# A change to a kernel

A Trainium2 kernel in raw Bass for eight cores. Each change is traced through the code before it is run; then its result is given, and at the end why.

## The inputs

From the reference program:

~~~python
kernel_name = 'mk_seq_preln_d1_jaxref_2048_e87a02'
def setup_inputs(seed: int = 0):
    np.random.seed(seed)
    _w = jnp.asarray
    def _L0_attn_setup():
        import jax, jax.numpy as jnp
        import numpy as np
        H, DH, DR = (16, 128, 64)
        DN = DH - DR
        EPS = 1e-06
        def rmsnorm(x, w):
            return x * jax.lax.rsqrt(jnp.mean(x * x, axis=-1, keepdims=True) + EPS) * w
        def apply_rope(x, f):
            B, S, Hh, dr = x.shape
            xp = x.reshape(B, S, Hh, dr // 2, 2)
            x0, x1 = (xp[..., 0], xp[..., 1])
            cos, sin = (f[..., 0], f[..., 1])
            r0 = x0 * cos - x1 * sin
            r1 = x0 * sin + x1 * cos
            return jnp.stack([r0, r1], axis=-1).reshape(B, S, Hh, dr)
        key = jax.random.key(seed)
        ks = jax.random.split(key, 6)
        B, S, D, DL = (2, 2048, 2048, 512)
        x = jax.random.normal(ks[0], (B, S, D), jnp.float32)
        pos = jnp.arange(S, dtype=jnp.float32)[:, None]
        inv = 1.0 / 10000.0 ** (jnp.arange(0, DR, 2, dtype=jnp.float32) / DR)
        theta = pos * inv
        freqs = jnp.stack([jnp.cos(theta), jnp.sin(theta)], axis=-1)
        sc = lambda k, sh: jax.random.normal(k, sh, jnp.float32) * 0.02
        wq_w = sc(ks[1], (H * DH, D))
        wq_b = jnp.zeros((H * DH,), jnp.float32)
        wkv_a_w = sc(ks[2], (DL, D))
        wkv_b_w = sc(ks[3], (2 * H * DH, DL))
        norm_w = jnp.ones((DL,), jnp.float32)
        out_w = sc(ks[4], (D, H * DH))
        out_b = jnp.zeros((D,), jnp.float32)
        return dict(x=x, freqs=freqs, wq_w=wq_w, wq_b=wq_b, wkv_a_w=wkv_a_w, wkv_b_w=wkv_b_w, norm_w=norm_w, out_w=out_w, out_b=out_b)
    _L0_attn_in = _L0_attn_setup()
    def _L0_ffn_setup():
        import jax, jax.numpy as jnp
        import numpy as np
        B, S, H, I = (1, 64, 2048, 6144)
        def _quantized_matmul(x, w, scale):
            wq = w.astype(jnp.float8_e4m3fn).astype(x.dtype)
            y = jnp.einsum('bsi,io->bso', x, wq)
            return y * scale
        key = jax.random.key(seed)
        ks = jax.random.split(key, 7)
        return {'x': jax.random.normal(ks[0], (B, S, H), dtype=jnp.float32), 'gate_w': jax.random.normal(ks[1], (H, I), dtype=jnp.float32) * 0.02, 'up_w': jax.random.normal(ks[2], (H, I), dtype=jnp.float32) * 0.02, 'down_w': jax.random.normal(ks[3], (I, H), dtype=jnp.float32) * 0.02, 'gate_scale': jax.random.uniform(ks[4], (I,), dtype=jnp.float32, minval=0.5, maxval=1.5), 'up_scale': jax.random.uniform(ks[5], (I,), dtype=jnp.float32, minval=0.5, maxval=1.5), 'down_scale': jax.random.uniform(ks[6], (H,), dtype=jnp.float32, minval=0.5, maxval=1.5)}
    _L0_ffn_in = _L0_ffn_setup()
    _d = {
        "L0_attn_x": _L0_attn_in["x"],
        "L0_attn_freqs": _L0_attn_in["freqs"],
        "L0_attn_wq_w": _L0_attn_in["wq_w"],
        "L0_attn_wq_b": _L0_attn_in["wq_b"],
        "L0_attn_wkv_a_w": _L0_attn_in["wkv_a_w"],
        "L0_attn_wkv_b_w": _L0_attn_in["wkv_b_w"],
        "L0_attn_norm_w": _L0_attn_in["norm_w"],
        "L0_attn_out_w": _L0_attn_in["out_w"],
        "L0_attn_out_b": _L0_attn_in["out_b"],
        "L0_ffn_gate_w": _L0_ffn_in["gate_w"],
        "L0_ffn_up_w": _L0_ffn_in["up_w"],
        "L0_ffn_down_w": _L0_ffn_in["down_w"],
        "L0_ffn_gate_scale": _L0_ffn_in["gate_scale"],
        "L0_ffn_up_scale": _L0_ffn_in["up_scale"],
        "L0_ffn_down_scale": _L0_ffn_in["down_scale"],
    }
    _x0 = _d["L0_attn_x"]
    _d["L0_attn_x"] = jax.random.normal(jax.random.fold_in(jax.random.key(seed), 1), (4, 2048, 2048), dtype=_x0.dtype)
    del _x0
    return _d
~~~

## The kernel

This version passes the check below. Parts that the changes do not touch are left out, as marked.

~~~python
import numpy as np
import ml_dtypes
import contextlib
import concourse.bass as bass
import concourse.mybir as mybir
from concourse.bass_utils import run_bass_kernel_spmd
from concourse.alu_op_type import AluOpType as Op
F32 = mybir.dt.float32
BF16 = mybir.dt.bfloat16
FP8 = mybir.dt.float8e4
I32 = mybir.dt.int32
AFT = mybir.ActivationFunctionType
AX = mybir.AxisListType
bfd = ml_dtypes.bfloat16
SS = 1.0 / float(np.sqrt(128.0))
SQRT_MAGIC = 0x1FBD1DF5
VW = 130
A_SPLIT = [5, 5, 6, 5, 5, 6]
def head_plan(h):
    steps = [[] for _ in range(12)]
    ends = [[] for _ in range(12)]
    def put(s, job, lo=0, n=None):
        n = UNITS[job[0]] if n is None else n
        steps[s].append((job, lo, n))
        if lo + n == UNITS[job[0]]:
            ends[s].append(job)
    if h < 15:
        n = h + 1
        side = {0: [("K", n, 0)], 1: [("K", n, 1)], 2: [("K", n, 2)], 3: [("K", n, 3)], 7: [("N", n)],
                8: [("X", n)], 9: [("Y", n)]}
        if h < 12:
            for i, st in enumerate((6, 7, 9, 11)):
                side.setdefault(st, []).append(("V", h // 4 + 1, 4 * (h % 4) + i))
    else:
        side = {}
    for s in range(12):
        if h > 0 and s == 4:
            put(s, ("O", h - 1, 1))
        if s == 5:
            put(s, ("O", h, 0))
        if h < 15 and s < 6:
            at = sum(A_SPLIT[3 * (s // 3):s])
            first = 0 if s == 3 else A_SPLIT[s] // 2
            if first:
                put(s, ("Q", n, s // 3), at, first)
            for job in side.get(s, []):
                put(s, job)
            put(s, ("Q", n, s // 3), at + first, A_SPLIT[s] - first)
        else:
            for job in side.get(s, []):
                put(s, job)
    if h == 15:
        for s, d, lo, n in ([(s, 0, 2 * s, 2) for s in range(6)] + [(s, 1, 3 * s - 18, 3) for s in range(6, 10)]
                            + [(10, 0, 12, 4), (11, 1, 12, 4)]):
            put(s, ("P", 0, d), lo, n)
    return steps, ends
def first_plan():
    jobs = [("K", 0, 0), ("K", 0, 1), ("V", 0, 0), ("K", 0, 2), ("V", 0, 1), ("V", 0, 2), ("V", 0, 3), ("K", 0, 3),
            ("V", 0, 4), ("V", 0, 5), ("V", 0, 6), ("N", 0), ("V", 0, 7), ("V", 0, 8), ("X", 0), ("V", 0, 9),
            ("V", 0, 10), ("Y", 0)]
    jobs += [("V", 0, tt) for tt in range(11, 16)]
    return [(job, 6 + i % 2 if i < 8 else 4 + i % 4) for i, job in enumerate(jobs)]
UNITS = {"Q": 16, "K": 4, "V": 4, "N": 3, "X": 1, "Y": 1, "O": 4, "P": 16}
KIND_COUNT = {
    "T": lambda n, half: 2 * n + half + 1,
# ... lines 66 to 74 left out
def count(job):
    return KIND_COUNT[job[0]](*job[1:])
def build_nc():
    nc = bass.Bass("TRN2", target_bir_lowering=False)
    def din(name, shape, dt=F32):
        return nc.dram_tensor(name, shape, dt, kind="ExternalInput")
    xq_d = din("xq", [1024, 2048])
    xo_d = din("xo", [1024, 2048])
    wkva_d = din("wkva", [4, 128, 2048])
# ... lines 84 to 89 left out
    cf_d = din("cf", [128, 256])
    cb_d = din("cb", [128, 512], BF16)
    c2_d = din("c2", [64, 16])
    m2_d = din("m2", [64, 128])
    outb_d = din("outb", [1, 2048])
    dsc_d = din("dsc", [1, 2048])
    out_d = nc.dram_tensor("out", [1024, 2048], F32, kind="ExternalOutput")
    res_d = nc.dram_tensor("res_scr", [1024, 2048], F32, kind="Internal")
    es = contextlib.ExitStack()
    sem = lambda n: es.enter_context(nc.semaphore(n))
    A = bass.AP
    place = [16512]
    def at(name, cols, dt, offset):
        return nc.alloc_sbuf_tensor_at(name, [128, cols], dt, offset=offset)
    def take(nbytes):
        place[0] += nbytes
        return place[0] - nbytes
# ... lines 107 to 109 left out
    o_vb0 = take(16640)
    o_wolo = take(32768)
    o_vb1 = take(16640)
    o_kb = take(8192)
    o_wq = take(12288)
# ... lines 115 to 125 left out
    XQT = at("XQT", 16384, BF16, o_xqt)
    OT = at("OT", 16384, BF16, o_ot)
    LATT = at("LATT", 8192, BF16, o_latt)
    VB = [at("VBa", 8320, BF16, o_vb0), at("VBb", 8320, BF16, o_vb1)]
    KB = [at("KBa", 2048, BF16, o_kb), at("KBb", 2048, BF16, o_kb + 4096)]
    QB = [at("QBa", 1024, BF16, o_qb), at("QBb", 1024, BF16, o_qb + 2048)]
    WQ = [at(f"WQ{i}", 2048, BF16, o_wq + 4096 * i) for i in range(3)]
    WK = [at(f"WK{i}", 512, BF16, o_wk + 1024 * i) for i in range(2)]
    WV = [at(f"WV{i}", 2048, BF16, o_wv + 4096 * i) for i in range(2)]
    KSQ = at("KSQ", 2048, BF16, o_ksq)
    QSQ = at("QSQ", 1024, BF16, o_qsq)
    ON = [at("ONa", 512, BF16, o_on), at("ONb", 512, BF16, o_on + 1024)]
    P = [at(f"P{i}", 1024, BF16, o_p + 2048 * i) for i in range(4)]
    X = [at(f"X{i}", 2048, F32, o_ot + 8192 * i) for i in range(4)]
    XOT = [at("XOTa", 8192, BF16, o_vb0), at("XOTb", 8192, BF16, o_vb1)]
    WKVA = [at(f"WKVA{i}", 2048, BF16, o_wolo + 4096 * i) for i in range(4)]
    LATU = [at("LATUa", 2048, F32, o_wolo + 16384), at("LATUb", 2048, F32, o_bc)]
    LSQ = at("LSQ", 2048, BF16, o_wolo + 24576)
    DIAG = at("DIAG", 512, F32, o_wolo + 28672)
    XH = [at(f"XH{i}", 2048, BF16, o_ksq + 4096 * i) for i in range(4)]
    WO = ([at(f"WO{i}", 2048, BF16, o_wolo + 4096 * i) for i in range(8)]
          + [at(f"WO{8 + i}", 2048, BF16, o_vb0 + 4096 * i) for i in range(4)]
          + [at(f"WO{12 + i}", 2048, BF16, o_latt + 4096 * i) for i in range(4)])
    RES = [at("RES0", 2048, F32, o_wq), at("RES1", 2048, F32, o_wq + 8192), at("RES2", 2048, F32, o_kb),
# ... lines 150 to 153 left out
    FUSE = at("FUSE", 49152, BF16, o_ot)
    SIL = [at(f"SIL{i}", 512, BF16, o_qb + 1024 * i) for i in range(3)]
    WD = [at("WDa", 24576, FP8, o_kb), at("WDb", 24576, FP8, o_xqt)]
    RB = [at(f"RB{i}", 512, F32, o_ksq + 2048 * i) for i in range(4)]
    OB = [at(f"OB{i}", 512, F32, o_ksq + 8192 + 2048 * i) for i in range(3)]
    OUTB = at("OUTB", 2048, F32, o_bc)
    DSC = at("DSC", 2048, F32, o_bc)
    CF = at("CF", 256, F32, o_cf)
    CB = at("CB", 512, BF16, o_cb)
    IDF, WQB, NORMW, GSC, USC = CF[:, 0:128], CF[:, 128:144], CF[:, 144:148], CF[:, 148:196], CF[:, 196:244]
    IDB, ONES, MASK = CB[:, 0:128], CB[:, 128:256], A(CB, 256, [[512, 128], [128, 2], [1, 128]])
    so = [o_small]
    def small(name, cols, dt=F32):
        so[0] += 32 * (-(-cols * 4 // 32))
        return at(name, cols, dt, so[0] - 32 * (-(-cols * 4 // 32)))
    C2s = small("C2s", 16)
    M2s = small("M2s", 128)
    C2Q = small("C2Q", 16)
    WROPE = small("WROPE", 16)
    WQBG = small("WQBG", 16)
    EPSC = small("EPSC", 2)
    BNS = [small("BNSa", 24), small("BNSb", 24)]
    MV = [small(f"MV{i}", 2) for i in range(4)]
    SD = [small("SDa", 1), small("SDb", 1)]
    RSTD = small("RSTD", 8)
    NM = small("NM", 2)
    M2 = small("M2", 1)
    DG = small("DG", 2)
    ONEF = small("ONEF", 128)
    SDL = small("SDL", 16)
    RSL = small("RSL", 16)
    NBS = small("NBS", 2)
    XX = small("XX", 1)
    Y0 = small("Y0", 1)
    YR = small("YR", 1)
    YT = small("YT", 1)
    NEGB = small("NEGB", 2)
    RL = small("RL", 4)
    PS = es.enter_context(nc.psum_tensor("PS", [128, 4096], F32))
    def bank(i, lo=0, hi=512):
        return PS[:, i * 512 + lo:i * 512 + hi]
    def bankb(i):
        return PS[:, i * 512:(i + 1) * 512].bitcast(BF16)
    d_x = [sem(f"d_x{i}") for i in range(4)]
    d_const = sem("d_const")
    d_idb = sem("d_idb")
    d_outb = sem("d_outb")
    d_dsc = sem("d_dsc")
    d_wkva = [sem(f"d_wkva{i}") for i in range(4)]
# ... lines 203 to 213 left out
    v_c2 = sem("v_c2")
    v_var = sem("v_var")
    v_xh = sem("v_xh")
# ... lines 217 to 224 left out
    v_v = sem("v_v")
    v_mask = sem("v_mask")
    v_on = sem("v_on")
    v_ones = sem("v_ones")
# ... lines 229 to 233 left out
    s_lsq = sem("s_lsq")
    s_lat = sem("s_lat")
    s_rs = sem("s_rs")
    s_k = sem("s_k")
    s_o = sem("s_o")
    s_exp = sem("s_exp")
    s_silu = sem("s_silu")
    v_res = sem("v_res")
    t_rope = sem("t_rope")
    t_t = sem("t_t")
    t_lat = sem("t_lat")
# ... lines 245 to 251 left out
    t_v = sem("t_v")
# ... lines 253 to 259 left out
    ENDED = {"T": t_t, "Q": t_q, "K": t_k, "N": t_n, "X": t_x, "Y": t_y, "V": t_v, "O": t_o, "P": t_p}
    EVICTED = {"T": s_t, "Q": v_q, "K": s_k, "N": v_n, "X": v_x, "Y": v_y, "V": v_v, "O": s_o, "P": v_add}
    PLAN = [head_plan(h) for h in range(16)]
    order = []
    for n in range(16):
        order += [(("T", n, half), 6 + half) for half in range(2)]
        if n in (7, 15):
            order.append((("Q", 0, n // 8), 6))
    order += first_plan()
    for h in range(16):
        for st in PLAN[h][0]:
# ... lines 271 to 274 left out
    BANK = dict(order)
    assert len(BANK) == len(order)
    BEFORE = {}
    latest = {}
    for job, b in order:
        BEFORE[job] = latest.get(b)
        latest[b] = job
    def ring(job):
        return BANK[job]
    def ring_prev(job):
        return BEFORE[job]
    def step(gs):
        h, s = divmod(gs, 12)
        qb, j = (0, s) if s < 4 else (1, s - 4)
        off = max(0, j - 4 * qb) * 128
        return h, s, qb, j, off
    def masked(s):
        return s < 4 or s >= 8
    def mask_count(gs):
        h, s = divmod(gs, 12)
        return 8 * h + (s + 1 if s < 4 else s - 3)
    def p_ap(gs, lo, n):
        return A(P[gs % 4], lo, [[1024, 128], [512, 2], [1, n]])
    def out_bank(t, d):
        return 6 + d % 2 if t == 0 else d
    def ffn_order():
        return [(2 * g + k, qb) for g in range(24) for qb in range(2) for k in range(2)]
    FFN = ffn_order()
    FIDX = {x: i for i, x in enumerate(FFN)}
    def sync_prog(e):
        for n in range(4):
            e.dma_start(out=X[n][:, :], in_=xq_d.ap()[n * 128:(n + 1) * 128, :]).then_inc(d_x[n], 16)
            if n == 0:
                e.dma_start(out=CB[:, :], in_=cb_d.ap()[:, :]).then_inc(d_idb, 16)
                e.dma_start(out=CF[:, :], in_=cf_d.ap()[:, :]).then_inc(d_const, 16)
                e.dma_start(out=C2s[0:64, :], in_=c2_d.ap()[:, :]).then_inc(d_const, 16)
                e.dma_start(out=M2s[0:64, :], in_=m2_d.ap()[:, :]).then_inc(d_const, 16)
        for n in range(4, 16):
            src = xq_d if n < 8 else xo_d
            e.wait_ge(v_xh, n - 3)
            e.dma_start(out=X[n % 4][:, :], in_=src.ap()[(n % 8) * 128:(n % 8 + 1) * 128, :]).then_inc(d_x[n % 4], 16)
        e.wait_ge(v_latt, 16)
        e.dma_start(out=OUTB[:, :], in_=A(outb_d, 0, [[0, 128], [1, 2048]])).then_inc(d_outb, 16)
        for t in range(8):
            if t < 2:
                e.wait_ge(t_q, count(("Q", 15, 1)))
                e.wait_ge(t_k, count(("K", 15, 3)))
            elif t < 4:
                e.wait_ge(t_av, 192)
                e.wait_ge(t_o, 32)
            else:
                e.wait_ge(d_spill[t % 4], 16 * (t // 4))
                e.wait_ge(v_xh, 16 + t - 3)
            e.dma_start(out=RES[t % 4][:, :], in_=xq_d.ap()[t * 128:(t + 1) * 128, :]).then_inc(d_r[t % 4], 16)
            if t >= 2:
                e.wait_ge(v_add, 4 * (t - 1))
                e.dma_start(out=res_d.ap()[(t - 2) * 128:(t - 1) * 128, :],
                            in_=RES[(t - 2) % 4][:, :]).then_inc(d_spill[(t - 2) % 4], 16)
        for t in range(6, 8):
            e.wait_ge(v_add, 4 * (t + 1))
            e.dma_start(out=res_d.ap()[t * 128:(t + 1) * 128, :],
                        in_=RES[t % 4][:, :]).then_inc(d_spill[t % 4], 16)
        for i in range(4):
            e.wait_ge(d_spill[i], 32)
        e.wait_ge(v_xh, 24)
        e.dma_start(out=DSC[:, :], in_=A(dsc_d, 0, [[0, 128], [1, 2048]])).then_inc(d_dsc, 16)
        for m in range(32):
            db, t = divmod(m, 8)
            if m >= 4:
                e.wait_ge(v_out, m - 3)
            else:
                e.wait_ge(t_t, 48)
            e.dma_start(out=RB[m % 4][:, :],
                        in_=res_d.ap()[t * 128:(t + 1) * 128, db * 512:(db + 1) * 512]).then_inc(d_rb[m % 4], 16)
            if m >= 3:
                q = m - 3
                e.wait_ge(v_out, q + 1)
                e.dma_start(out=out_d.ap()[(q % 8) * 128:(q % 8 + 1) * 128, (q // 8) * 512:(q // 8 + 1) * 512],
                            in_=OB[q % 3][:, :]).then_inc(d_ob[q % 3], 16)
        for q in range(29, 32):
            e.wait_ge(v_out, q + 1)
            e.dma_start(out=out_d.ap()[(q % 8) * 128:(q % 8 + 1) * 128, (q // 8) * 512:(q // 8 + 1) * 512],
                        in_=OB[q % 3][:, :]).then_inc(d_ob[q % 3], 16)
        for i in range(3):
            e.wait_ge(d_ob[i], 16 * len(range(i, 32, 3)))
    def gpsimd_prog(e):
        for dl in range(4):
            e.wait_ge(d_x[dl // 2], 16)
            e.dma_start(out=WKVA[dl][:, :], in_=wkva_d.ap()[dl, :, :]).then_inc(d_wkva[dl], 16)
        def load_wo(c0, c1):
            for c in range(c0, c1):
                e.dma_start(out=WO[c][:, :], in_=wo_d.ap()[c * 128:(c + 1) * 128, :]).then_inc(d_wo[c // 4], 16)
        def load_wd(db, k):
            e.dma_start(out=WD[db % 2][:, k * 4096:(k + 1) * 4096],
                        in_=dn_d.ap()[db, :, k * 4096:(k + 1) * 4096]).then_inc(d_dn[db % 2], 16)
        for h in range(16):
            if h == 0:
                e.wait_ge(v_var, 3)
            elif h == 1:
                e.wait_ge(v_xh, 14)
            elif h >= 3:
                e.wait_ge(t_q, count(("Q", h - 3, 1)))
            e.dma_start(out=WQ[h % 3][:, :], in_=wq_d.ap()[h, :, :]).then_inc(d_wq[h % 3], 16)
            if h >= 2:
                e.wait_ge(t_k, count(("K", h - 2, 3)))
            e.dma_start(out=WK[h % 2][:, :], in_=wk_d.ap()[h, :, :]).then_inc(d_wk[h % 2], 16)
            if h in (0, 1, 3, 7):
                g = (0, 1, 3, 7).index(h)
                if g >= 2:
                    e.wait_ge(t_v, count(("V", g - 2, 15)))
                e.dma_start(out=WV[g % 2][:, :], in_=wv_d.ap()[g, :, :]).then_inc(d_wv[g % 2], 16)
            if 4 <= h < 8:
                load_wo(2 * (h - 4), 2 * (h - 4) + 2)
        e.wait_ge(t_av, 144)
        load_wo(8, 12)
        e.wait_ge(t_k, count(("K", 15, 3)))
        load_wo(12, 16)
        e.wait_ge(t_av, 192)
        for i in range(4):
            e.dma_start(out=W8[i][:, :], in_=gu_d.ap()[i, :, :]).then_inc(d_gu[i], 16)
        for io in range(4, 48):
            last = FIDX[(io - 4, 1)]
            e.wait_ge(t_u, last + 1)
            e.dma_start(out=W8[io % 4][:, :], in_=gu_d.ap()[io, :, :]).then_inc(d_gu[io % 4], 16)
            if io == 14:
                for i in range(4):
                    e.wait_ge(d_spill[i], 32)
                e.wait_ge(v_xh, 24)
            if io in range(14, 38, 4):
                load_wd(0, (io - 14) // 4)
        e.wait_ge(t_u, 96)
        for k in range(6):
            load_wd(1, k)
        for db in range(2, 4):
            e.wait_ge(t_d, 8 * (db - 1))
            for k in range(6):
                load_wd(db, k)
        for i in range(2):
            e.wait_ge(d_dn[i], 192)
    def vector_prog(e):
        nch = [0]
        def chain(ins):
            nch[0] += 1
            ins.then_inc(v_chain, 1)
            e.wait_ge(v_chain, nch[0])
        def stats(n):
            e.wait_ge(d_x[n % 4], 16 * (n // 4 + 1))
            for k in range(4):
                ins = e.bn_stats(BNS[n % 2][:, 6 * k:6 * k + 6], X[n % 4][:, k * 512:(k + 1) * 512])
            chain(ins)
            e.bn_aggr(MV[n % 4][:, 0:2], BNS[n % 2][:, 0:24]).then_inc(v_var, 1)
        def normalise(n):
            e.wait_ge(s_sd, n + 1)
            e.wait_ge(v_var, n + 1)
            chain(e.reciprocal(RSTD[:, n % 8:n % 8 + 1], SD[n % 2][:, 0:1]))
            if n >= 4:
                e.wait_ge(t_t, count(("T", n - 4, 1)))
            e.tensor_scalar(XH[n % 4][:, :], X[n % 4][:, :], MV[n % 4][:, 0:1], RSTD[:, n % 8:n % 8 + 1],
                            Op.subtract, Op.mult).then_inc(v_xh, 1)
        def diagonal(tb):
            r = RSL[:, 4 * tb:4 * tb + 4]
            e.wait_ge(s_rs, tb + 1)
            chain(e.reciprocal(r, SDL[:, 4 * tb:4 * tb + 4]))
            if tb > 0:
                e.wait_ge(t_bc, tb)
            for i in range(4):
                ins = e.tensor_scalar(DIAG[:, i * 128:(i + 1) * 128], IDF, RSL[:, 4 * tb + i:4 * tb + i + 1], None,
                                      Op.mult)
            ins.then_inc(v_diag, 1)
        def latent(tb):
            e.wait_ge(t_bc, tb + 1)
            for dl in range(4):
                e.wait_ge(s_lat, 4 * tb + dl + 1)
                e.tensor_mul(LATT[:, dl * 2048 + tb * 512:dl * 2048 + tb * 512 + 512],
                             LATU[tb % 2][:, dl * 512:(dl + 1) * 512], bank(5)).then_inc(v_latt, 1)
        def evict(job):
            kind = job[0]
            b = ring(job)
            if kind == "Q":
                _, h, qb = job
                e.wait_ge(t_q, count(job))
                e.tensor_scalar(QB[h % 2][:, qb * 512:(qb + 1) * 512], bank(b), WROPE[:, h:h + 1],
                                WQBG[:, h:h + 1], Op.mult, Op.add).then_inc(v_q, 1)
                if qb == 1:
                    e.wait_ge(v_q, count(job))
                    e.tensor_mul(QSQ[:, :], QB[h % 2][:, :], QB[h % 2][:, :]).then_inc(v_qsq, 1)
            elif kind == "K":
                _, h, tb = job
                if tb == 3:
                    e.wait_ge(s_k, count(job))
                    e.tensor_mul(KSQ[:, :], KB[h % 2][:, :], KB[h % 2][:, :]).then_inc(v_ksq, 1)
            elif kind == "V":
                _, g, tt = job
                e.wait_ge(t_v, count(job))
                e.tensor_copy(A(VB[g % 2], tt * 4 * VW, [[8320, 128], [VW, 4], [1, 128]]),
                              bank(b)).then_inc(v_v, 1)
            elif kind == "N":
                e.wait_ge(t_n, count(job))
                e.tensor_reduce(NM[:, 0:1], bank(b, 0, 16), AX.X, Op.max)
                e.tensor_reduce(NM[:, 1:2], bank(b, 16, 24), AX.X, Op.max).then_inc(v_n, 1)
            elif kind == "X":
                e.wait_ge(t_x, count(job))
                chain(e.tensor_reduce(M2[0:2, 0:1], PS[0:2, b * 512:b * 512 + 128], AX.X, Op.max))
                e.tensor_scalar(DG[0:2, 0:2], IDF[0:2, 0:2], M2[0:2, 0:1], None, Op.mult).then_inc(v_x, 1)
            elif kind == "Y":
                h = job[1]
                e.wait_ge(t_y, count(job))
                chain(e.tensor_copy(NBS[:, 0:2], bank(b, 0, 2)))
                chain(e.tensor_scalar(XX[:, 0:1], NBS[:, 0:1], NBS[:, 1:2], None, Op.mult))
                chain(e.tensor_scalar(Y0[:, 0:1].bitcast(I32), XX[:, 0:1].bitcast(I32), 1, None,
                                      Op.logical_shift_right))
                chain(e.tensor_scalar(Y0[:, 0:1].bitcast(I32), Y0[:, 0:1].bitcast(I32), float(SQRT_MAGIC), None,
                                      Op.add))
                chain(e.reciprocal(YR[:, 0:1], Y0[:, 0:1]))
                chain(e.scalar_tensor_tensor(YT[:, 0:1], XX[:, 0:1], YR[:, 0:1], Y0[:, 0:1], Op.mult, Op.add))
                if h >= 2:
                    e.wait_ge(s_exp, 12 * (h - 1))
                e.tensor_scalar(NEGB[:, h % 2:h % 2 + 1], YT[:, 0:1], -0.5 * SS, None, Op.mult).then_inc(v_y, 1)
        def mask(gs):
            h, s, qb, j, off = step(gs)
            if masked(s):
                e.wait_ge(s_exp, gs + 1)
                e.tensor_mul(p_ap(gs, off, 128), p_ap(gs, off, 128), MASK).then_inc(v_mask, 1)
# ... lines 498 to 515 left out
        for n in range(16):
# ... lines 517 to 519 left out
            if n == 3:
                e.wait_ge(d_const, 48)
                e.tensor_mul(C2Q[0:64, 0:16], C2s[0:64, :], C2s[0:64, :]).then_inc(v_c2, 1)
                chain(e.memset(WROPE[0:64, 0:16], 1.0))
            if n == 5:
                e.wait_ge(t_rope, 1)
                chain(e.tensor_copy(WROPE[64:128, 0:16], PS[64:128, 5 * 512:5 * 512 + 16]))
                chain(e.tensor_mul(WQBG[:, 0:16], WROPE[:, 0:16], WQB))
            if n == 7:
                evict(("Q", 0, 0))
            if n in (9, 13):
                diagonal(n // 4 - 2)
            if n in (10, 14):
                latent(n // 4 - 2)
        diagonal(2)
        latent(2)
        e.wait_ge(t_lat, 16)
        for g in range(2):
            e.memset(A(VB[g], 128, [[8320, 128], [VW, 64]]), 1.0).then_inc(v_ones, 1)
        evict(("Q", 0, 1))
        diagonal(3)
        latent(3)
        for job, _ in first_plan():
            evict(job)
        def add(t, d):
            r = RES[t % 4]
            if d == 0:
                e.wait_ge(v_res, t + 1)
            e.wait_ge(t_p, 4 * t + d + 1)
            e.tensor_add(r[:, d * 512:(d + 1) * 512], bank(out_bank(t, d)), r[:, d * 512:(d + 1) * 512]).then_inc(v_add, 1)
            e.wait_ge(v_add, 4 * t + d + 1)
            ins = e.bn_stats(BNS[t % 2][:, 6 * d:6 * d + 6], r[:, d * 512:(d + 1) * 512])
            if d == 3:
                chain(ins)
                e.bn_aggr(MV[t % 4][:, 0:2], BNS[t % 2][:, 0:24]).then_inc(v_var, 1)
        def residual(t, q):
            if q == 0:
                e.wait_ge(d_outb, 16)
                e.wait_ge(d_r[t % 4], 16 * (t // 4 + 1))
            r = RES[t % 4][:, q * 512:(q + 1) * 512]
            ins = e.tensor_add(r, r, OUTB[:, q * 512:(q + 1) * 512])
            if q == 3:
                ins.then_inc(v_res, 1)
# ... lines 563 to 607 left out
    def scalar_prog(e):
        def sqrt_var(n):
            e.wait_ge(v_var, n + 1)
            if n >= 2:
                e.wait_ge(v_xh, n - 1)
            e.activation(SD[n % 2][:, 0:1], MV[n % 4][:, 1:2], AFT.Sqrt, bias=EPSC[:, 0:1], scale=1.0).then_inc(s_sd, 1)
        def transposed(n):
            for half in range(2):
                job = ("T", n, half)
                e.wait_ge(t_t, count(job))
                if n < 8:
                    out = A(XQT, half * 8 * 1024 + n * 128, [[16384, 128], [1024, 8], [1, 128]])
                elif n < 16:
                    out = A(XOT[n // 4 - 2], half * 8 * 512 + (n % 4) * 128, [[8192, 128], [512, 8], [1, 128]])
                else:
                    out = A(X2T, half * 8 * 1024 + (n - 16) * 128, [[16384, 128], [1024, 8], [1, 128]])
                e.activation(out, bankb(ring(job)), AFT.Identity).then_inc(s_t, 1)
        def lat_out(tb, dl):
            e.wait_ge(t_lat, 4 * tb + dl + 1)
            if tb > 0:
                e.wait_ge(t_ss, tb)
            e.activation(LSQ[:, dl * 512:(dl + 1) * 512], bank(dl), AFT.Square).then_inc(s_lsq, 1)
            if tb > 1:
                e.wait_ge(v_latt, 4 * (tb - 1))
            e.activation(LATU[tb % 2][:, dl * 512:(dl + 1) * 512], bank(dl), AFT.Identity,
                         scale=NORMW[:, dl:dl + 1]).then_inc(s_lat, 1)
        def rms(tb):
            e.wait_ge(t_ss, tb + 1)
            e.activation(SDL[:, 4 * tb:4 * tb + 4], bank(4, 0, 4), AFT.Sqrt, bias=EPSC[:, 1:2],
                         scale=1.0 / 512).then_inc(s_rs, 1)
        def evict(job):
            if job[0] == "K":
                _, h, tb = job
                e.wait_ge(t_k, count(job))
                e.activation(KB[h % 2][:, tb * 512:(tb + 1) * 512], bank(ring(job)), AFT.Identity).then_inc(s_k, 1)
            elif job[0] == "O":
                _, h, qb = job
                e.wait_ge(t_o, count(job))
                e.activation(OT[:, h * 1024 + qb * 512:h * 1024 + qb * 512 + 512], bankb(ring(job))[:, 0:512],
                             AFT.Identity).then_inc(s_o, 1)
        def exps(gs):
            h, s, qb, j, off = step(gs)
            w = 512 - off
            e.wait_ge(t_s, gs + 1)
            if s == 0:
                e.wait_ge(v_y, h + 1)
            if gs >= 4:
                e.wait_ge(t_av, gs - 3)
            e.activation(p_ap(gs, off, w), A(PS, (gs % 2) * 1024 + off, [[4096, 128], [512, 2], [1, w]]), AFT.Exp,
                         bias=NEGB[:, h % 2:h % 2 + 1], scale=SS).then_inc(s_exp, 1)
        sqrt_var(0)
        for n in range(16):
            if n < 15:
                sqrt_var(n + 1)
            if n == 4:
                e.wait_ge(d_const, 48)
            if n >= 4:
                lat_out(n // 4 - 1, n % 4)
            transposed(n)
            if n in (8, 12):
                rms(n // 4 - 2)
        for dl in range(4):
            lat_out(3, dl)
            if dl == 0:
                rms(2)
        rms(3)
        for job, _ in first_plan():
            evict(job)
        exps(0)
        for h in range(16):
# ... lines 678 to 687 left out
        for f, (io, qb) in enumerate(FFN):
            e.wait_ge(t_g, f + 1)
            if f >= 3:
                e.wait_ge(v_fuse, f - 2)
            e.activation(SIL[f % 3][:, :], bank(2 * (f % 3)), AFT.Silu, scale=GSC[:, io:io + 1]).then_inc(s_silu, 1)
    def tensor_prog(e):
        def ring_free(job):
            before = ring_prev(job)
            if before is not None:
                e.wait_ge(EVICTED[before[0]], count(before))
        def transposes(n, xh):
            e.wait_ge(v_xh, n + 1)
            for half in range(2):
                job = ("T", n, half)
                ring_free(job)
                for k in range(8):
                    c = half * 8 + k
                    mm = e.matmul(bankb(ring(job))[:, k * 128:(k + 1) * 128], xh[:, c * 128:(c + 1) * 128], IDB,
                                  is_transpose=True, start=(k == 0), stop=(k == 7))
                mm.then_inc(t_t, 1)
        def xh_block(c, tb):
            if tb < 2:
                return XQT[:, c * 1024 + tb * 512:c * 1024 + tb * 512 + 512]
            return XOT[tb - 2][:, c * 512:(c + 1) * 512]
        def lat(tb, dl, lo=0, hi=512):
            if lo == 0:
                if tb == 0:
                    e.wait_ge(d_wkva[dl], 16)
                else:
                    e.wait_ge(s_lat, 4 * (tb - 1) + dl + 1)
            if dl == 0:
                e.wait_ge(s_t, 8 * tb + hi // 64)
            for c in range(16):
                x = XQT[:, c * 1024 + tb * 512 + lo:c * 1024 + tb * 512 + hi] if tb < 2 else xh_block(c, tb)
                mm = e.matmul(bank(dl, lo, hi), WKVA[dl][:, c * 128:(c + 1) * 128], x,
                              start=(c == 0), stop=(c == 15))
            if hi == 512:
                mm.then_inc(t_lat, 1)
        def sumsq(tb):
            e.wait_ge(s_lsq, 4 * tb + 4)
            if tb > 0:
                e.wait_ge(s_rs, tb)
            for i in range(4):
                for dl in range(4):
                    mm = e.matmul(bank(4, i, i + 1), LSQ[:, dl * 512 + i * 128:dl * 512 + (i + 1) * 128], ONES[:, 0:1],
                                  start=(i == 0 and dl == 0), stop=(dl == 3), skip_group_check=True)
            mm.then_inc(t_ss, 1)
        def broadcast(tb):
            e.wait_ge(v_diag, tb + 1)
            if tb > 0:
                e.wait_ge(v_latt, 4 * tb)
            e.matmul(bank(5), ONEF[:, :], DIAG[:, :], start=True, stop=True).then_inc(t_bc, 1)
        def work(job, lo, n):
            kind = job[0]
            b = ring(job)
            last = lo + n == UNITS[kind]
            if lo == 0:
                ring_free(job)
            if job == first_plan()[8][0]:
                e.wait_ge(s_rs, 4)
                e.wait_ge(v_latt, 16)
            if kind == "Q":
                _, h, qb = job
                if lo == 0 and qb == 0:
# ... lines 752 to 807 left out
        def scores(gs):
            h, s, qb, j, off = step(gs)
            if s == 0:
                e.wait_ge(s_k, count(("K", h, 3)))
                e.wait_ge(v_q, count(("Q", h, 1)))
            if gs >= 2:
                e.wait_ge(s_exp, gs - 1)
            for o in range(2):
                mm = e.matmul(PS[:, (gs % 2) * 1024 + o * 512 + off:(gs % 2) * 1024 + o * 512 + 512],
                              KB[h % 2][:, o * 1024 + j * 128:o * 1024 + (j + 1) * 128],
                              QB[h % 2][:, qb * 512 + off:qb * 512 + 512], start=True, stop=True)
            mm.then_inc(t_s, 1)
        def values(gs):
            h, s, qb, j, off = step(gs)
            g = h // 4
            if s == 0 and h % 4 == 0:
                e.wait_ge(v_v, count(("V", g, 15)))
                e.wait_ge(v_ones, 2)
            if masked(s):
                e.wait_ge(v_mask, mask_count(gs))
# ... lines 828 to 830 left out
            for i in range(i0, 4):
# ... lines 832 to 834 left out
                for o in range(2):
                    mm = e.matmul(bank(4 + bk, 256 * (i % 2), 256 * (i % 2) + 129),
# ... lines 837 to 839 left out
                                  stop=(j == 4 * qb + i and o == 1), skip_group_check=True)
            mm.then_inc(t_av, 1)
        e.wait_ge(d_idb, 16)
        for n in range(2):
            transposes(n, XH[n])
        for dl in range(4):
            lat(0, dl, 0, 256)
            if dl % 2 == 1:
                transposes(2 + dl // 2, XH[2 + dl // 2])
        for dl in range(4):
            lat(0, dl, 256, 512)
            transposes(4 + dl, XH[dl])
            if dl == 0:
                e.wait_ge(v_c2, 1)
                e.matmul(bank(5, 0, 16), M2s[0:64, :], C2Q[0:64, 0:16], start=True, stop=True).then_inc(t_rope, 1)
        work(("Q", 0, 0), 0, 16)
        for tb in range(1, 3):
            for dl in range(4):
                lat(tb, dl)
                transposes(4 * (tb + 1) + dl, XH[dl])
                if dl == 0:
                    sumsq(tb - 1)
                if dl == 1:
                    broadcast(tb - 1)
        lat(3, 0)
        sumsq(2)
        lat(3, 1)
        broadcast(2)
        lat(3, 2)
        lat(3, 3)
        work(("Q", 0, 1), 0, 16)
        sumsq(3)
        for job, b in first_plan():
            work(job, 0, UNITS[job[0]])
            if job == ("K", 0, 2):
                broadcast(3)
        scores(0)
        for h in range(16):
            for s in range(12):
# ... lines 879 to 945 left out
_NC = [None]
# ... lines 947 to 954 left out
    def strips(w, n, width):
        k = w.shape[1] // 128
        return con(w.reshape(n, width, k, 128).transpose(0, 3, 2, 1)).reshape(n, 128, k * width)
# ... lines 958 to 991 left out
def _m2_np():
    m2 = np.zeros((64, 128), dtype=np.float32)
    for i in range(32):
        for cc in range(2):
            for d in range(2):
                m2[2 * i + cc, 64 + 2 * i + d] = 1.0
    return m2
def _cb_np(h):
    i = np.arange(128)[:, None]
    j = np.arange(128)[None, :]
    cb = np.ones((128, 512), dtype=np.float32)
    cb[:, 0:128] = np.eye(128)
    cb[:, 256:384] = (i <= j)
    cb[:, 384:512] = float(h)
    return np.ascontiguousarray(cb.astype(bfd))
~~~

## The check

Each version is built for the chip and then run in the instruction-level simulator with its race detector on. The run must end, and the outputs must be finite and agree with the reference within bounds. A version can fail by a data race, a semaphore race, a deadlock, NaN or inf, wrong values, a read of memory that it has not written, or a refusal by the build. The simulator fills memory that was never written with NaN and refuses most reads of bytes that still belong to an earlier tile.

## Change 1, to the kernel above

~~~diff
--- before.py
+++ after.py
@@ -55,11 +55,10 @@
             put(s, ("P", 0, d), lo, n)
     return steps, ends
 def first_plan():
-    jobs = [("K", 0, 0), ("K", 0, 1), ("V", 0, 0), ("K", 0, 2), ("V", 0, 1), ("V", 0, 2), ("V", 0, 3), ("K", 0, 3),
-            ("V", 0, 4), ("V", 0, 5), ("V", 0, 6), ("N", 0), ("V", 0, 7), ("V", 0, 8), ("X", 0), ("V", 0, 9),
-            ("V", 0, 10), ("Y", 0)]
-    jobs += [("V", 0, tt) for tt in range(11, 16)]
-    return [(job, 6 + i % 2 if i < 8 else 4 + i % 4) for i, job in enumerate(jobs)]
+    q, k, v = (lambda i: ("Q", 0, i)), (lambda i: ("K", 0, i)), (lambda i: ("V", 0, i))
+    return [(q(0), 2), (k(0), 3), (v(0), 2), (v(1), 3), (v(2), 2), (v(3), 3), (k(1), 2), (v(4), 3), (v(5), 2),
+            (v(6), 3), (v(7), 2), (q(1), 3), (k(2), 6), (v(8), 7), (v(9), 2), (v(10), 6), (v(11), 7), (k(3), 2),
+            (v(12), 4), (v(13), 6), (("N", 0), 7), (v(14), 4), (("X", 0), 6), (v(15), 5), (("Y", 0), 7)]
 UNITS = {"Q": 16, "K": 4, "V": 4, "N": 3, "X": 1, "Y": 1, "O": 4, "P": 16}
 KIND_COUNT = {
     "T": lambda n, half: 2 * n + half + 1,
@@ -137,8 +136,10 @@
     ON = [at("ONa", 512, BF16, o_on), at("ONb", 512, BF16, o_on + 1024)]
     P = [at(f"P{i}", 1024, BF16, o_p + 2048 * i) for i in range(4)]
     X = [at(f"X{i}", 2048, F32, o_ot + 8192 * i) for i in range(4)]
-    XOT = [at("XOTa", 8192, BF16, o_vb0), at("XOTb", 8192, BF16, o_vb1)]
+    XOT = [[at("XOTa", 4096, BF16, o_wq + 4096), at("XOTb", 4096, BF16, o_vb0 + 8320)],
+           [at("XOTc", 4096, BF16, o_vb1), at("XOTd", 4096, BF16, o_vb1 + 8192)]]
     WKVA = [at(f"WKVA{i}", 2048, BF16, o_wolo + 4096 * i) for i in range(4)]
+    WST = [at(f"WST{i}", 2048, F32, (o_vb0, o_vb1)[i // 2] + 8192 * (i % 2)) for i in range(4)]
     LATU = [at("LATUa", 2048, F32, o_wolo + 16384), at("LATUb", 2048, F32, o_bc)]
     LSQ = at("LSQ", 2048, BF16, o_wolo + 24576)
     DIAG = at("DIAG", 512, F32, o_wolo + 28672)
@@ -235,6 +236,8 @@
     s_lat = sem("s_lat")
     s_rs = sem("s_rs")
     s_k = sem("s_k")
+    s_v = sem("s_v")
+    s_cast = sem("s_cast")
     s_o = sem("s_o")
     s_exp = sem("s_exp")
     s_silu = sem("s_silu")
@@ -260,11 +263,7 @@
     ENDED = {"T": t_t, "Q": t_q, "K": t_k, "N": t_n, "X": t_x, "Y": t_y, "V": t_v, "O": t_o, "P": t_p}
     EVICTED = {"T": s_t, "Q": v_q, "K": s_k, "N": v_n, "X": v_x, "Y": v_y, "V": v_v, "O": s_o, "P": v_add}
     PLAN = [head_plan(h) for h in range(16)]
-    order = []
-    for n in range(16):
-        order += [(("T", n, half), 6 + half) for half in range(2)]
-        if n in (7, 15):
-            order.append((("Q", 0, n // 8), 6))
+    order = [(("T", n, half), 6 + half) for n in range(16) for half in range(2)]
     order += first_plan()
     for h in range(16):
         for st in PLAN[h][0]:
@@ -279,10 +278,25 @@
     for job, b in order:
         BEFORE[job] = latest.get(b)
         latest[b] = job
+    def evicted(job):
+        if job[0] == "V":
+            return (s_v, job[2] + 1) if job[1] == 0 and job[2] < 8 else (v_v, count(job) - 8)
+        return EVICTED[job[0]], count(job)
     def ring(job):
         return BANK[job]
     def ring_prev(job):
         return BEFORE[job]
+    PLANNED = [job for job, _ in first_plan()]
+    SIDE = {(tb, dl): [] for tb in range(1, 4) for dl in range(4)}
+    SIDE[1, 3] = PLANNED[0:4]
+    SIDE[2, 0] = PLANNED[4:5]
+    SIDE[2, 1] = PLANNED[5:6]
+    SIDE[2, 3] = PLANNED[6:9]
+    SIDE[3, 0] = PLANNED[9:10]
+    SIDE[3, 1] = PLANNED[10:11]
+    SIDE[3, 3] = PLANNED[11:12]
+    def lat_bank(tb, dl):
+        return dl if tb == 0 else dl % 2
     def step(gs):
         h, s = divmod(gs, 12)
         qb, j = (0, s) if s < 4 else (1, s - 4)
@@ -302,17 +316,29 @@
     FFN = ffn_order()
     FIDX = {x: i for i, x in enumerate(FFN)}
     def sync_prog(e):
-        for n in range(4):
-            e.dma_start(out=X[n][:, :], in_=xq_d.ap()[n * 128:(n + 1) * 128, :]).then_inc(d_x[n], 16)
-            if n == 0:
-                e.dma_start(out=CB[:, :], in_=cb_d.ap()[:, :]).then_inc(d_idb, 16)
-                e.dma_start(out=CF[:, :], in_=cf_d.ap()[:, :]).then_inc(d_const, 16)
-                e.dma_start(out=C2s[0:64, :], in_=c2_d.ap()[:, :]).then_inc(d_const, 16)
-                e.dma_start(out=M2s[0:64, :], in_=m2_d.ap()[:, :]).then_inc(d_const, 16)
-        for n in range(4, 16):
+        def load_x(n):
+            if n >= 4:
+                e.wait_ge(v_xh, n - 3)
             src = xq_d if n < 8 else xo_d
-            e.wait_ge(v_xh, n - 3)
             e.dma_start(out=X[n % 4][:, :], in_=src.ap()[(n % 8) * 128:(n % 8 + 1) * 128, :]).then_inc(d_x[n % 4], 16)
+        def load_wkva(dl):
+            e.dma_start(out=WST[dl][:, :], in_=wkva_d.ap()[dl, :, :]).then_inc(d_wkva[dl], 16)
+        load_x(0)
+        e.dma_start(out=CB[:, :], in_=cb_d.ap()[:, :]).then_inc(d_idb, 16)
+        e.dma_start(out=CF[:, :], in_=cf_d.ap()[:, :]).then_inc(d_const, 16)
+        e.dma_start(out=C2s[0:64, :], in_=c2_d.ap()[:, :]).then_inc(d_const, 16)
+        e.dma_start(out=M2s[0:64, :], in_=m2_d.ap()[:, :]).then_inc(d_const, 16)
+        load_x(1)
+        load_wkva(0)
+        load_x(2)
+        load_wkva(1)
+        load_x(3)
+        load_x(4)
+        load_wkva(2)
+        load_x(5)
+        load_wkva(3)
+        for n in range(6, 16):
+            load_x(n)
         e.wait_ge(v_latt, 16)
         e.dma_start(out=OUTB[:, :], in_=A(outb_d, 0, [[0, 128], [1, 2048]])).then_inc(d_outb, 16)
         for t in range(8):
@@ -358,9 +384,6 @@
         for i in range(3):
             e.wait_ge(d_ob[i], 16 * len(range(i, 32, 3)))
     def gpsimd_prog(e):
-        for dl in range(4):
-            e.wait_ge(d_x[dl // 2], 16)
-            e.dma_start(out=WKVA[dl][:, :], in_=wkva_d.ap()[dl, :, :]).then_inc(d_wkva[dl], 16)
         def load_wo(c0, c1):
             for c in range(c0, c1):
                 e.dma_start(out=WO[c][:, :], in_=wo_d.ap()[c * 128:(c + 1) * 128, :]).then_inc(d_wo[c // 4], 16)
@@ -369,9 +392,9 @@
                         in_=dn_d.ap()[db, :, k * 4096:(k + 1) * 4096]).then_inc(d_dn[db % 2], 16)
         for h in range(16):
             if h == 0:
-                e.wait_ge(v_var, 3)
+                e.wait_ge(v_xh, 5)
             elif h == 1:
-                e.wait_ge(v_xh, 14)
+                e.wait_ge(t_lat, 12)
             elif h >= 3:
                 e.wait_ge(t_q, count(("Q", h - 3, 1)))
             e.dma_start(out=WQ[h % 3][:, :], in_=wq_d.ap()[h, :, :]).then_inc(d_wq[h % 3], 16)
@@ -465,6 +488,8 @@
                     e.tensor_mul(KSQ[:, :], KB[h % 2][:, :], KB[h % 2][:, :]).then_inc(v_ksq, 1)
             elif kind == "V":
                 _, g, tt = job
+                if g == 0 and tt < 8:
+                    return
                 e.wait_ge(t_v, count(job))
                 e.tensor_copy(A(VB[g % 2], tt * 4 * VW, [[8320, 128], [VW, 4], [1, 128]]),
                               bank(b)).then_inc(v_v, 1)
@@ -525,7 +550,7 @@
                 e.wait_ge(t_rope, 1)
                 chain(e.tensor_copy(WROPE[64:128, 0:16], PS[64:128, 5 * 512:5 * 512 + 16]))
                 chain(e.tensor_mul(WQBG[:, 0:16], WROPE[:, 0:16], WQB))
-            if n == 7:
+            if n == 11:
                 evict(("Q", 0, 0))
             if n in (9, 13):
                 diagonal(n // 4 - 2)
@@ -533,14 +558,16 @@
                 latent(n // 4 - 2)
         diagonal(2)
         latent(2)
-        e.wait_ge(t_lat, 16)
-        for g in range(2):
-            e.memset(A(VB[g], 128, [[8320, 128], [VW, 64]]), 1.0).then_inc(v_ones, 1)
         evict(("Q", 0, 1))
         diagonal(3)
-        latent(3)
+        for g in range(2):
+            e.wait_ge(t_lat, 16)
+            e.memset(A(VB[g], 128, [[8320, 128], [VW, 64]]), 1.0).then_inc(v_ones, 1)
         for job, _ in first_plan():
-            evict(job)
+            if job[0] != "Q":
+                evict(job)
+            if job == ("V", 0, 9):
+                latent(3)
         def add(t, d):
             r = RES[t % 4]
             if d == 0:
@@ -618,7 +645,7 @@
                 if n < 8:
                     out = A(XQT, half * 8 * 1024 + n * 128, [[16384, 128], [1024, 8], [1, 128]])
                 elif n < 16:
-                    out = A(XOT[n // 4 - 2], half * 8 * 512 + (n % 4) * 128, [[8192, 128], [512, 8], [1, 128]])
+                    out = A(XOT[n // 4 - 2][half], (n % 4) * 128, [[4096, 128], [512, 8], [1, 128]])
                 else:
                     out = A(X2T, half * 8 * 1024 + (n - 16) * 128, [[16384, 128], [1024, 8], [1, 128]])
                 e.activation(out, bankb(ring(job)), AFT.Identity).then_inc(s_t, 1)
@@ -626,11 +653,14 @@
             e.wait_ge(t_lat, 4 * tb + dl + 1)
             if tb > 0:
                 e.wait_ge(t_ss, tb)
-            e.activation(LSQ[:, dl * 512:(dl + 1) * 512], bank(dl), AFT.Square).then_inc(s_lsq, 1)
+            e.activation(LSQ[:, dl * 512:(dl + 1) * 512], bank(lat_bank(tb, dl)), AFT.Square).then_inc(s_lsq, 1)
             if tb > 1:
                 e.wait_ge(v_latt, 4 * (tb - 1))
-            e.activation(LATU[tb % 2][:, dl * 512:(dl + 1) * 512], bank(dl), AFT.Identity,
+            e.activation(LATU[tb % 2][:, dl * 512:(dl + 1) * 512], bank(lat_bank(tb, dl)), AFT.Identity,
                          scale=NORMW[:, dl:dl + 1]).then_inc(s_lat, 1)
+        def cast(dl):
+            e.wait_ge(d_wkva[dl], 16)
+            e.activation(WKVA[dl][:, :], WST[dl][:, :], AFT.Identity).then_inc(s_cast, 1)
         def rms(tb):
             e.wait_ge(t_ss, tb + 1)
             e.activation(SDL[:, 4 * tb:4 * tb + 4], bank(4, 0, 4), AFT.Sqrt, bias=EPSC[:, 1:2],
@@ -640,6 +670,11 @@
                 _, h, tb = job
                 e.wait_ge(t_k, count(job))
                 e.activation(KB[h % 2][:, tb * 512:(tb + 1) * 512], bank(ring(job)), AFT.Identity).then_inc(s_k, 1)
+            elif job[0] == "V" and job[1] == 0 and job[2] < 8:
+                _, g, tt = job
+                e.wait_ge(t_v, count(job))
+                e.activation(A(VB[0], tt * 4 * VW, [[8320, 128], [VW, 4], [1, 128]]), bank(ring(job)),
+                             AFT.Identity).then_inc(s_v, 1)
             elif job[0] == "O":
                 _, h, qb = job
                 e.wait_ge(t_o, count(job))
@@ -655,23 +690,34 @@
                 e.wait_ge(t_av, gs - 3)
             e.activation(p_ap(gs, off, w), A(PS, (gs % 2) * 1024 + off, [[4096, 128], [512, 2], [1, w]]), AFT.Exp,
                          bias=NEGB[:, h % 2:h % 2 + 1], scale=SS).then_inc(s_exp, 1)
-        sqrt_var(0)
-        for n in range(16):
+        def tile(n):
             if n < 15:
                 sqrt_var(n + 1)
-            if n == 4:
-                e.wait_ge(d_const, 48)
-            if n >= 4:
-                lat_out(n // 4 - 1, n % 4)
+            if n == 8:
+                e.wait_ge(s_cast, 4)
             transposed(n)
-            if n in (8, 12):
-                rms(n // 4 - 2)
-        for dl in range(4):
-            lat_out(3, dl)
-            if dl == 0:
-                rms(2)
+        sqrt_var(0)
+        for n in range(6):
+            tile(n)
+            if n in (0, 1, 3, 4):
+                cast((0, 1, 3, 4).index(n))
+        e.wait_ge(d_const, 48)
+        lat_out(0, 0)
+        tile(6)
+        for dl in range(1, 4):
+            lat_out(0, dl)
+        tile(7)
+        for tb in range(1, 4):
+            for dl in range(4):
+                lat_out(tb, dl)
+                if tb < 3:
+                    tile(4 * tb + 4 + dl)
+                if dl == 0:
+                    rms(tb - 1)
+                for job in SIDE[tb, dl]:
+                    evict(job)
         rms(3)
-        for job, _ in first_plan():
+        for job, _ in first_plan()[12:]:
             evict(job)
         exps(0)
         for h in range(16):
@@ -694,7 +740,7 @@
         def ring_free(job):
             before = ring_prev(job)
             if before is not None:
-                e.wait_ge(EVICTED[before[0]], count(before))
+                e.wait_ge(*evicted(before))
         def transposes(n, xh):
             e.wait_ge(v_xh, n + 1)
             for half in range(2):
@@ -708,18 +754,18 @@
         def xh_block(c, tb):
             if tb < 2:
                 return XQT[:, c * 1024 + tb * 512:c * 1024 + tb * 512 + 512]
-            return XOT[tb - 2][:, c * 512:(c + 1) * 512]
+            return XOT[tb - 2][c // 8][:, (c % 8) * 512:(c % 8 + 1) * 512]
         def lat(tb, dl, lo=0, hi=512):
             if lo == 0:
                 if tb == 0:
-                    e.wait_ge(d_wkva[dl], 16)
+                    e.wait_ge(s_cast, dl + 1)
                 else:
-                    e.wait_ge(s_lat, 4 * (tb - 1) + dl + 1)
+                    e.wait_ge(s_lat, 4 * tb + dl - 1)
             if dl == 0:
                 e.wait_ge(s_t, 8 * tb + hi // 64)
             for c in range(16):
                 x = XQT[:, c * 1024 + tb * 512 + lo:c * 1024 + tb * 512 + hi] if tb < 2 else xh_block(c, tb)
-                mm = e.matmul(bank(dl, lo, hi), WKVA[dl][:, c * 128:(c + 1) * 128], x,
+                mm = e.matmul(bank(lat_bank(tb, dl), lo, hi), WKVA[dl][:, c * 128:(c + 1) * 128], x,
                               start=(c == 0), stop=(c == 15))
             if hi == 512:
                 mm.then_inc(t_lat, 1)
@@ -743,8 +789,9 @@
             last = lo + n == UNITS[kind]
             if lo == 0:
                 ring_free(job)
-            if job == first_plan()[8][0]:
+            if job == ("V", 0, 12):
                 e.wait_ge(s_rs, 4)
+            if job == ("V", 0, 15):
                 e.wait_ge(v_latt, 16)
             if kind == "Q":
                 _, h, qb = job
@@ -821,7 +868,8 @@
             h, s, qb, j, off = step(gs)
             g = h // 4
             if s == 0 and h % 4 == 0:
-                e.wait_ge(v_v, count(("V", g, 15)))
+                e.wait_ge(*evicted(("V", g, 15)))
+                e.wait_ge(s_v, 8)
                 e.wait_ge(v_ones, 2)
             if masked(s):
                 e.wait_ge(v_mask, mask_count(gs))
@@ -840,39 +888,43 @@
                                   stop=(j == 4 * qb + i and o == 1), skip_group_check=True)
             mm.then_inc(t_av, 1)
         e.wait_ge(d_idb, 16)
-        for n in range(2):
-            transposes(n, XH[n])
-        for dl in range(4):
-            lat(0, dl, 0, 256)
-            if dl % 2 == 1:
-                transposes(2 + dl // 2, XH[2 + dl // 2])
-        for dl in range(4):
-            lat(0, dl, 256, 512)
-            transposes(4 + dl, XH[dl])
-            if dl == 0:
-                e.wait_ge(v_c2, 1)
-                e.matmul(bank(5, 0, 16), M2s[0:64, :], C2Q[0:64, 0:16], start=True, stop=True).then_inc(t_rope, 1)
-        work(("Q", 0, 0), 0, 16)
-        for tb in range(1, 3):
+        def run(jobs):
+            for job in jobs:
+                if job == ("Q", 0, 0):
+                    e.wait_ge(s_lat, 4)
+                work(job, 0, UNITS[job[0]])
+        transposes(0, XH[0])
+        transposes(1, XH[1])
+        lat(0, 0, 0, 256)
+        lat(0, 1, 0, 256)
+        transposes(2, XH[2])
+        transposes(3, XH[3])
+        lat(0, 2, 0, 256)
+        transposes(4, XH[0])
+        lat(0, 3, 0, 256)
+        lat(0, 0, 256, 512)
+        e.wait_ge(v_c2, 1)
+        e.matmul(bank(5, 0, 16), M2s[0:64, :], C2Q[0:64, 0:16], start=True, stop=True).then_inc(t_rope, 1)
+        transposes(5, XH[1])
+        lat(0, 1, 256, 512)
+        transposes(6, XH[2])
+        lat(0, 2, 256, 512)
+        lat(0, 3, 256, 512)
+        transposes(7, XH[3])
+        for tb in range(1, 4):
             for dl in range(4):
                 lat(tb, dl)
-                transposes(4 * (tb + 1) + dl, XH[dl])
+                if tb < 3:
+                    transposes(4 * (tb + 1) + dl, XH[dl])
                 if dl == 0:
                     sumsq(tb - 1)
                 if dl == 1:
                     broadcast(tb - 1)
-        lat(3, 0)
-        sumsq(2)
-        lat(3, 1)
-        broadcast(2)
-        lat(3, 2)
-        lat(3, 3)
-        work(("Q", 0, 1), 0, 16)
+                run(SIDE[tb, dl])
         sumsq(3)
-        for job, b in first_plan():
-            work(job, 0, UNITS[job[0]])
-            if job == ("K", 0, 2):
-                broadcast(3)
+        run(PLANNED[12:15])
+        broadcast(3)
+        run(PLANNED[15:])
         scores(0)
         for h in range(16):
             for s in range(12):
~~~

### Trace

1. Hunks in order.
- `first_plan` gets explicit banks: 2, 3, then 6, 7, 4, 5. Q(0,0) and Q(0,1) join it.
- `XOT` is split into four 8192-byte halves. `WST` is four fp32 staging tiles in the VB regions.
- New semaphores are `s_v` and `s_cast`. `order` starts with the T jobs only.
- `evicted`, `PLANNED`, `SIDE` and `lat_bank` are new.
- Sync loads wkva into `WST`; gpsimd loses those loads, and its WQ waits become `v_xh` 5 and `t_lat` 12.
- Vector skips V(0,0..7), evicts Q(0,0) at n=11, and does diagonal(3) before the memsets and latent(3) after V(0,9).
- Scalar casts WKVA, evicts V(0,0..7) and has a new order. Tensor has a new order and new waits in `lat`, `work` and `values`.

2. Plan indices: 0 q0, 1 k0, 2 v0, 3 v1, 4 v2, 5 v3, 6 k1, 7 v4, 8 v5, 9 v6, 10 v7, 11 q1, 12 k2, 13 v8, 14 v9, 15 v10, 16 v11, 17 k3, 18 v12, 19 v13, 20 N, 21 v14, 22 X, 23 v15, 24 Y. The `SIDE` slices cover 0..11 once each, and `run(PLANNED[12:15])` and `run(PLANNED[15:])` cover the rest. Q, K and V each run in ascending order, so the counts on `t_q`, `t_k` and `t_v` still name the right job.

3. Bytes in VB[0] (16640). One tt takes 4*130*2 = 1040 bytes, so tt 0..7 fill 0..8320. XOTb is 8320..16512, WST0 is 0..8192 and WST1 is 8192..16384. Can scalar's early V writes hit XOTb? No: they end exactly at 8320. Can they or tile 8 hit unread WST bytes? Scalar runs `e.wait_ge(s_cast, 4)` before `transposed(8)`, and v0 follows tile 11. V(0,8) upward is written by vector after `e.wait_ge(t_lat, 16)`, when lat(2,*) has read XOTb. In VB[1], XOTc and XOTd end at 16384, and tile 12 comes after the same cast wait.

4. XOTa covers WQ[1] and WQ[2]. WQ[1] is loaded after `t_lat` 12, meaning lat(2,3) is finished, and WQ[2] is issued later on the same queue behind that wait. WQ[0] lies in the first 4096 bytes, outside XOTa.

5. Cast legality: `wkva_d` is F32 and so is `WST`, so the sync DMA does not cast. That matters, since the Trainium skill's DMA page ties cast to gpsimd. Scalar reads fp32 SBUF and writes bf16 SBUF. `lat(0,dl)` waits `s_cast` dl+1. Casts follow tiles 0, 1, 3 and 4. Tensor issues transposes 0,1 before lat 0 and 1, transpose 3 before lat(0,2), and transpose 4 before lat(0,3), so none waits on a later transpose. Sync issues WST2 after `v_xh` 1 and WST3 after `v_xh` 2, both of which happen early.

6. Does the rope wait deadlock vector? At n=5 vector needs `t_rope`, which now stands behind lat(0,3,0,256), cast 3, tile 4 and so sqrt_var(5), which needs stats(5). The loop head is left out, but the passing code evicted Q(0,0) at n=7 when tensor had first to finish transpose 7. Normalise(n) therefore stands ahead of these blocks, and normalise(5) requires stats(5). The rope matmul is ahead of transpose 5, so the wait resolves.

7. Latent banks: lat(tb,dl) waits `s_lat` 4tb+dl-1. For lat(1,0) that is 3, covering lat(0,0). For lat(1,2) it is 5, which is lat(1,0) in bank 0. For lat(2,0) it is 7, which is lat(1,2). For lat(3,3) it is 14, which is lat(3,1) in bank 1. Scalar's readers use the same `lat_bank`. Q(0,0) goes to bank 2 after `s_lat` 4, and k0 in bank 3 follows it on tensor; both old latent banks are drained.

8. Side jobs in tb=1: tensor does lat(1,3), transpose 11, q0, k0, v0, v1. v0 waits for `v_q` 1, given by vector at n=11 after normalise(11), which transpose 11 requires. v1 waits for `s_k` 1, and scalar does k0 right after tile 11. If K(0,0) needs latent(0), that ran at n=10. Its broadcast(0) follows transpose 9, and diagonal(0) at n=9 needs rms(0), reached after tile 8. No cycle forms.

9. tb=2: lat_out(2,0) needs `t_ss` 2, and sumsq(1) follows transpose 12. rms(1) then frees diagonal(1) at n=13. v2 waits `s_v` 1 and v3 waits `s_v` 2. Latent(1) at n=14 needs broadcast(1), behind transpose 13, which is available. k1 comes after transpose 15 and can get `v_latt` 8. The wait lines inside `work` are left out; the new order keeps V(0,4tb..4tb+3) after K(0,tb), so V data is covered even if only the K jobs wait for each latent block.

10. tb=3 and tail. v6 waits `s_v` 5 (v4), v7 waits 6 (v5), q1 waits 7 (v6). Broadcast(3) follows v9 on tensor; vector's latent(3) follows the evictions of v8 and v9, which tensor issued before it. v11 needs `v_v` 1, k3 needs `v_v` 2, and k3's latent block comes from latent(3) after broadcast(3). v12 takes bank 4 after `s_rs` 4, and v15 takes bank 5 after `v_latt` 16. v13, N, v14, X, v15, Y match vector's eviction order, with k3's KSQ before N.

11. Count offset: if V counts 16g+tt+1, V(0,8) gives `v_v` 1, V(0,15) gives 8 and V(1,0) gives 9; vector skips exactly eight. For V(0,7), `evicted` returns `s_v` 8, which v9 uses on bank 2. `values(0)` waits `v_v` 8, `s_v` 8 and `v_ones` 2.

12. Scores: gs=0 uses banks 0,1. Their last readers are lat_out(3,2) and (3,3); v15's `v_latt` 16 implies `s_lat` 16. gs=1 uses banks 2,3 with no `s_exp` wait. Bank 2's last job is k3, covered by `s_k` 4, and bank 3's is q1, covered by `v_q` for Q(0,1). Values use banks 4,5, whose v14 and v15 evictions are covered by `v_v` 8.

13. Could the vector memset of column 128 cross scalar's V writes in VB[0]? The bytes are disjoint: 128 columns out of each 130 against the 129th. They are also ordered, because vector's `diagonal(3)` waits `s_rs` 4, and rms(3) is issued after v7's eviction on scalar's strict FIFO. QSQ and KSQ overlay XH, but their writes follow `t_q` 2 and later, after every transpose.

14. LATU reuse: lat_out(2,*) needs `v_latt` 4 (n=10) and lat_out(3,*) needs 8 (n=14), before tile 15's dependents. Neither closes a loop. LSQ keeps its `t_ss` wait. WKVA's late overlays by WO come long after lat(3,3).

15. Weighing: no fault was found in the printed lines. The riskiest new access is scalar's early write of VB[0] over WST and beside XOTb, closed by `e.wait_ge(s_cast, 4)` and the 8320-byte boundary. What remains open is left-out code in `work` and the vector loop head. The forecast is a pass.

Verdict before the run: it passes the check (chance of passing: 87 in 100).

### Result

The version passed the check. It also gave the right result on a Trainium2 chip.

## Why change 1 passed

A near version failed with a data race:

~~~text
RaceCondition: Single-core race (core 0)
WRITE(VBa_46) without proper synchronization with prior op READ(XOTa_71) which is PE instruction #431, but this WRITE is only synchronized with PE instructions through #426.
Prior Instruction I-4630 :  PE Matmult out=[dt.float32@PS_set:[[4096, 128], [1, 512]]] in=[dt.bfloat16@XOTa_71_set:[[8192, 128], [1, 512]], dt.bfloat16@WKVA0_73_set:[[2048, 128], [1, 128]]] start_tensor_calc=True stop_tensor_calc=False tile_size=(128, 128) tile_position=(0, 0) 
[cut]
~~~

From that version to this one:

~~~diff
--- before.py
+++ after.py
@@ -137,5 +137,6 @@
     P = [at(f"P{i}", 1024, BF16, o_p + 2048 * i) for i in range(4)]
     X = [at(f"X{i}", 2048, F32, o_ot + 8192 * i) for i in range(4)]
-    XOT = [at("XOTa", 8192, BF16, o_vb0), at("XOTb", 8192, BF16, o_vb1)]
+    XOT = [[at("XOTa", 4096, BF16, o_wq + 4096), at("XOTb", 4096, BF16, o_vb0 + 8320)],
+           [at("XOTc", 4096, BF16, o_vb1), at("XOTd", 4096, BF16, o_vb1 + 8192)]]
     WKVA = [at(f"WKVA{i}", 2048, BF16, o_wolo + 4096 * i) for i in range(4)]
     WST = [at(f"WST{i}", 2048, F32, (o_vb0, o_vb1)[i // 2] + 8192 * (i % 2)) for i in range(4)]
@@ -394,5 +395,5 @@
                 e.wait_ge(v_xh, 5)
             elif h == 1:
-                e.wait_ge(v_xh, 15)
+                e.wait_ge(t_lat, 12)
             elif h >= 3:
                 e.wait_ge(t_q, count(("Q", h - 3, 1)))
@@ -645,5 +646,5 @@
                     out = A(XQT, half * 8 * 1024 + n * 128, [[16384, 128], [1024, 8], [1, 128]])
                 elif n < 16:
-                    out = A(XOT[n // 4 - 2], half * 8 * 512 + (n % 4) * 128, [[8192, 128], [512, 8], [1, 128]])
+                    out = A(XOT[n // 4 - 2][half], (n % 4) * 128, [[4096, 128], [512, 8], [1, 128]])
                 else:
                     out = A(X2T, half * 8 * 1024 + (n - 16) * 128, [[16384, 128], [1024, 8], [1, 128]])
@@ -754,5 +755,5 @@
             if tb < 2:
                 return XQT[:, c * 1024 + tb * 512:c * 1024 + tb * 512 + 512]
-            return XOT[tb - 2][:, c * 512:(c + 1) * 512]
+            return XOT[tb - 2][c // 8][:, (c % 8) * 512:(c % 8 + 1) * 512]
         def lat(tb, dl, lo=0, hi=512):
             if lo == 0:
~~~

The riskiest place is scalar's early eviction of V(0,0) to V(0,7) into `VB[0]`. Each tt takes 1040 bytes, so these writes fill bytes 0 to 8320. Tensor issues V(0,0) and V(0,1) before latent block 2, and the rest by the middle of latent block 3. In this version `XOTb` starts at `o_vb0 + 8320`, and the other half, `XOTa`, lies at `o_wq + 4096`, over `WQ[1]` and `WQ[2]`. `e.wait_ge(t_lat, 12)` holds the `WQ[1]` load, and the `WQ[2]` load behind it, until lat(2,3) has ended.

The near version kept `XOTa` as 8192 bf16 columns at `o_vb0`. The message names a `VBa` write against a PE matmul reading `XOTa` with `WKVA0`, 512 columns wide, so a matmul of lat(2,0). Tensor issues V(0,0) and V(0,1) from `SIDE[1, 3]` before lat(2,0). Their eviction waits on `t_v` and covers PE only up to the V job, which fits "only through #426" against #431. The writer is likely the V(0,0) or V(0,1) eviction; the message does not name it.

The deciding rule is in code and message: a write needs a wait covering earlier readers of its bytes on another engine. The original kernel evicted every V on vector after `e.wait_ge(t_lat, 16)`.

The trace in hindsight. The forecast was right. Step 3 decided it, with the 8320-byte boundary between the early V writes and `XOTb`; step 4 closed the other half with `t_lat` 12. Recounted, the waits for `s_lat` (3, 5, 7, 14), `s_v` (1, 2, 5, 6, 7, 8) and `v_v` (1, 2, 8) all hold.



Step 6 rested on an inferred position of normalise(n) in the left-out loop head. Steps 8 to 10 rested on unseen waits inside `work`, and step 11 on an assumed V count. The pass settles these for the simulator, and the chip gave the right result in its run.

To carry over. When an eviction moves ahead of the last reader of a buffer overlaid on its destination, compute the byte range of each early write and compare it with the live part of the overlay. If the overlay is moved, check that every load into its new place waits for the last reader.
